# FFN block: activation transposes moved to the DMA queue, and hidden quantisation moved to ScalarE in two halves

A Trainium2 kernel in raw Bass, reviewed for correctness before it was run.

## The reference

~~~python
import numpy as np
import jax
import jax.numpy as jnp
def _softmax(x, axis=-1):
    return jax.nn.softmax(x, axis=axis)
def _gelu(x):
    return jax.nn.gelu(x, approximate=True)
def _silu(x):
    return jax.nn.silu(x)
def _sigmoid(x):
    return jax.nn.sigmoid(x)
def _layernorm(x, axis=-1, eps=1e-05):
    m = jnp.mean(x, axis=axis, keepdims=True)
    v = jnp.var(x, axis=axis, keepdims=True)
    return (x - m) / jnp.sqrt(v + eps)
def _scatter_add(tgt, idx, src, axis=0):
    return tgt.at[idx].add(src)
def _segment_sum(src, seg, n):
    return jax.ops.segment_sum(src, seg, n)
kernel_name = 'mk_flamingo_gated_d1_seqx_r4_8085e8'
def setup_inputs(seed: int=0):
    np.random.seed(seed)
    _w = jnp.asarray
    def _rec_inputs():
        import jax
        import jax.numpy as jnp
        _rk = jax.random.key(seed)
        x = -0.0003929 + 0.9999 * jax.random.normal(jax.random.fold_in(_rk, 1), (32, 100, 512), jnp.float32)
        _lenS = 100 - jax.random.randint(jax.random.fold_in(_rk, 7), (32,), 0, max(1, 100 // 4) + 1, jnp.int32)
        _lenS2 = 361 - jax.random.randint(jax.random.fold_in(_rk, 8), (32,), 0, max(1, 361 // 4) + 1, jnp.int32)
        _ctx_1024P = jax.random.normal(jax.random.fold_in(_rk, 11), (32, 16, 256), jnp.float32)
        _ctx_1024c = jax.random.dirichlet(jax.random.fold_in(_rk, 511), 0.3 * jnp.ones((16,), jnp.float32), (32, 361))
        _ctx_1024t = jnp.einsum('bsk,bkd->bsd', _ctx_1024c, _ctx_1024P)
        _ctx_1024t = _ctx_1024t * jax.lax.rsqrt(jnp.mean(jnp.square(_ctx_1024t)) + 1e-12) * 0.953939
        ctx_1024 = 0.000227908 + 0.99994 * (_ctx_1024t + 0.3 * jax.random.normal(jax.random.fold_in(_rk, 611), (32, 361, 256), jnp.float32))
        _g = jax.random.normal(jax.random.fold_in(_rk, 9001), (2, 1), jnp.float32)
        _g = jnp.sign(_g) * jnp.maximum(jnp.abs(_g), 1.0) + (_g == 0) * 1.0
        g_xattn = _g[0]
        g_ffn = _g[1]
        return (x, ctx_1024, g_xattn, g_ffn)
    x, ctx_1024, g_xattn, g_ffn = _rec_inputs()
    def _L0_xattn_setup():
        import jax, jax.numpy as jnp
        import numpy as np
        EPS = 1e-05
        def rmsnorm(x, g, eps=EPS):
            var = jnp.mean(jnp.square(x), axis=-1, keepdims=True)
            return x * jax.lax.rsqrt(var + eps) * g
        key = jax.random.key(seed)
        ks = jax.random.split(key, 8)
        B, Sq, Skv = (2, 1024, 128)
        dim, cdim, H, D = (512, 256, 16, 128)
        inner = H * D
        s = lambda f: 1.0 / np.sqrt(f)
        return {'hidden_states': jax.random.normal(ks[0], (B, Sq, dim), jnp.float32), 'encoder_hidden_states': jax.random.normal(ks[1], (B, Skv, cdim), jnp.float32), 'Wq': jax.random.normal(ks[2], (dim, inner), jnp.float32) * s(dim), 'Wk': jax.random.normal(ks[3], (cdim, inner), jnp.float32) * s(cdim), 'Wv': jax.random.normal(ks[4], (cdim, inner), jnp.float32) * s(cdim), 'Wo': jax.random.normal(ks[5], (inner, dim), jnp.float32) * s(inner), 'gq': jnp.ones((D,), jnp.float32), 'gk': jnp.ones((D,), jnp.float32)}
    _L0_xattn_all = _L0_xattn_setup()
    _L0_xattn_in = {k: v for k, v in _L0_xattn_all.items() if k in ('Wq', 'Wk', 'Wv', 'Wo', 'gq', 'gk')}
    del _L0_xattn_all
    def _L0_ffn_setup():
        import jax, jax.numpy as jnp
        import numpy as np
        EPS = 1e-05
        def _weight_quant(w):
            scale = jnp.clip(jnp.mean(jnp.abs(w)), EPS, None)
            wq = jnp.clip(jnp.round(w / scale), -1.0, 1.0) * scale
            return w + jax.lax.stop_gradient(wq - w)
        def _act_quant(x):
            scale = 127.0 / jnp.clip(jnp.max(jnp.abs(x), axis=-1, keepdims=True), EPS, None)
            xq = jnp.clip(jnp.round(x * scale), -128.0, 127.0) / scale
            return x + jax.lax.stop_gradient(xq - x)
        def _bitlinear(x, w):
            return jnp.einsum('...i,oi->...o', _act_quant(x), _weight_quant(w))
        key = jax.random.key(seed)
        k1, k2, k3, k4 = jax.random.split(key, 4)
        d_model, d_ffn = (512, 2048)
        B, S = (4, 512)
        x = jax.random.normal(k1, (B, S, d_model), dtype=jnp.float32)
        w_gate = jax.random.normal(k2, (d_ffn, d_model), dtype=jnp.float32) * d_model ** (-0.5)
        w_up = jax.random.normal(k3, (d_ffn, d_model), dtype=jnp.float32) * d_model ** (-0.5)
        w_down = jax.random.normal(k4, (d_model, d_ffn), dtype=jnp.float32) * d_ffn ** (-0.5)
        return {'x': x, 'w_gate': w_gate, 'w_up': w_up, 'w_down': w_down}
    _L0_ffn_all = _L0_ffn_setup()
    _L0_ffn_in = {k: v for k, v in _L0_ffn_all.items() if k in ('w_gate', 'w_up', 'w_down')}
    del _L0_ffn_all
    return {'x': x, 'ctx_1024': ctx_1024, 'g_xattn': g_xattn, 'g_ffn': g_ffn, 'L0_xattn_Wq': _L0_xattn_in['Wq'], 'L0_xattn_Wk': _L0_xattn_in['Wk'], 'L0_xattn_Wv': _L0_xattn_in['Wv'], 'L0_xattn_Wo': _L0_xattn_in['Wo'], 'L0_xattn_gq': _L0_xattn_in['gq'], 'L0_xattn_gk': _L0_xattn_in['gk'], 'L0_ffn_w_gate': _L0_ffn_in['w_gate'], 'L0_ffn_w_up': _L0_ffn_in['w_up'], 'L0_ffn_w_down': _L0_ffn_in['w_down']}
def reference(x, ctx_1024, g_xattn, g_ffn, L0_xattn_Wq, L0_xattn_Wk, L0_xattn_Wv, L0_xattn_Wo, L0_xattn_gq, L0_xattn_gk, L0_ffn_w_gate, L0_ffn_w_up, L0_ffn_w_down):
    import jax
    import jax.numpy as jnp
    def _L0_xattn_ref(hidden_states, encoder_hidden_states, Wq, Wk, Wv, Wo, gq, gk):
        import jax, jax.numpy as jnp
        import numpy as np
        EPS = 1e-05
        def rmsnorm(x, g, eps=EPS):
            var = jnp.mean(jnp.square(x), axis=-1, keepdims=True)
            return x * jax.lax.rsqrt(var + eps) * g
        B, Sq, _ = hidden_states.shape
        Skv = encoder_hidden_states.shape[1]
        D = gq.shape[0]
        H = Wq.shape[1] // D
        scale = 1.0 / np.sqrt(D)
        q = (hidden_states @ Wq).reshape(B, Sq, H, D)
        k = (encoder_hidden_states @ Wk).reshape(B, Skv, H, D)
        v = (encoder_hidden_states @ Wv).reshape(B, Skv, H, D)
        q = rmsnorm(q, gq)
        k = rmsnorm(k, gk)
        scores = jnp.einsum('bqhd,bkhd->bhqk', q, k) * scale
        attn = jax.nn.softmax(scores, axis=-1)
        out = jnp.einsum('bhqk,bkhd->bqhd', attn, v)
        out = out.reshape(B, Sq, H * D)
        return out @ Wo
    def _L0_ffn_ref(x, w_gate, w_up, w_down):
        import jax, jax.numpy as jnp
        import numpy as np
        EPS = 1e-05
        def _weight_quant(w):
            scale = jnp.clip(jnp.mean(jnp.abs(w)), EPS, None)
            wq = jnp.clip(jnp.round(w / scale), -1.0, 1.0) * scale
            return w + jax.lax.stop_gradient(wq - w)
        def _act_quant(x):
            scale = 127.0 / jnp.clip(jnp.max(jnp.abs(x), axis=-1, keepdims=True), EPS, None)
            xq = jnp.clip(jnp.round(x * scale), -128.0, 127.0) / scale
            return x + jax.lax.stop_gradient(xq - x)
        def _bitlinear(x, w):
            return jnp.einsum('...i,oi->...o', _act_quant(x), _weight_quant(w))
        gate = _bitlinear(x, w_gate)
        up = _bitlinear(x, w_up)
        return _bitlinear(jax.nn.silu(gate) * up, w_down)
    x = x + jnp.tanh(g_xattn[0]) * _L0_xattn_ref(_layernorm(x, axis=-1), ctx_1024, L0_xattn_Wq, L0_xattn_Wk, L0_xattn_Wv, L0_xattn_Wo, L0_xattn_gq, L0_xattn_gk)
    x = x + jnp.tanh(g_ffn[0]) * _L0_ffn_ref(_layernorm(x, axis=-1), L0_ffn_w_gate, L0_ffn_w_up, L0_ffn_w_down)
    return x
_drawn_inputs = setup_inputs
def setup_inputs(seed=0):
    import zlib
    import numpy as np
    out = dict(_drawn_inputs(seed))
    spreads = {'L0_xattn_gq': (1.0, 0.2), 'L0_xattn_gk': (1.0, 0.569)}
    factors = {}
    for name, (base, spread) in spreads.items():
        noise = np.random.default_rng([zlib.crc32(name.encode()), seed]).standard_normal(out[name].shape)
        drawn = base * np.exp(spread * noise) if base else spread * noise
        out[name] = jnp.asarray(drawn.astype(out[name].dtype))
    for name, factor in factors.items():
        out[name] = (out[name] * factor).astype(out[name].dtype)
    return out
~~~

## The kernel before

This version passed the check below.

Parts that the change does not touch are left out, as marked.

~~~python
import concourse.bass as bass
from concourse import mybir
from contextlib import ExitStack
F32 = mybir.dt.float32
BF16 = mybir.dt.bfloat16
ALU = mybir.AluOpType
ACT = mybir.ActivationFunctionType
AX_X = mybir.AxisListType.X
EPS = 1e-5
ROUND = 1.5 * 2.0 ** 23
QMAX = 127.0
def started(value):
    return not isinstance(value, int) or value > 0
def product(pe, out, w_hi, w_lo, m_hi, m_lo, first, last):
    pe.matmul(out, w_hi, m_hi, start=first, stop=False)
    pe.matmul(out, w_hi, m_lo, start=False, stop=False)
    return pe.matmul(out, w_lo, m_hi, start=False, stop=last)
def attention_block(nc, x, ctx, g_xattn, wq, wk, wv, wo, gq, gk, x1):
    B, SQ, DM = x.shape
    _, SK, DC = ctx.shape
    D = gq.shape[0]
    INNER = wq.shape[1]
    H = INNER // D
    P = 128
    PAIRS = B // 2
    QT = 2 * SQ
    G = 4
    NG = H // G
    UNITS = 2 * NG
    CM = DM // P
    CC = DC // P
    KVT = -(-SK // P)
    KV = [min(P, SK - t * P) for t in range(KVT)]
    SKP = SK + SK % 2
    SKF = KVT * P
    SQR = -(-SQ // 16) * 16
    NT = DM // P
    TWO = 2
    QD = G // TWO
    YB = NT // TWO
    PIECE = INNER // 2
# ... lines 42 to 81 left out
    AT_FIRST = {k: n for n, k in enumerate(shared_uses(True, False))}
    AT_LOOP = {k: n for n, k in enumerate(shared_uses(False, False))}
    AT_LAST = {k: n for n, k in enumerate(shared_uses(False, True))}
    USES = len(AT_LOOP)
# ... lines 86 to 102 left out
    with ExitStack() as stack:
        def sb(name, shape, dt):
            return stack.enter_context(nc.sbuf_tensor(name, shape, dt))
        def sem(name):
            return stack.enter_context(nc.semaphore(name))
# ... lines 108 to 120 left out
        STAGES = len(slots)
# ... lines 122 to 145 left out
        def bank(name):
            return stack.enter_context(nc.psum_tensor(name, [P, 512], F32))
# ... lines 148 to 177 left out
        for w, hi, lo, n in ((wk, wk_hi, wk_lo, CC), (wq, wq_hi, wq_lo, CM), (wv, wv_hi, wv_lo, CC)):
# ... lines 179 to 181 left out
            if hi is wk_hi:
                WK_PIECES = len(pieces)
            if hi is wq_hi:
                WQ_PIECES = len(pieces)
        wo_heads = wo.rearrange("(h p) n -> p h n", p=P)
        PER = PIECE // DM
# ... lines 188 to 272 left out
        def _(eng):
# ... lines 274 to 293 left out
            def scores(i, u, h):
# ... lines 295 to 301 left out
                product(pe, score_ps[h % 2][0:SQ, 0:SK], qT_hi[:, g, h, qs], qT_lo[:, g, h, qs],
                        kT[:, b, 0, h, 0:SK], kT[:, b, 1, h, 0:SK], True, True).then_inc(scored, 1)
            def mixed(i, u, c):
                v = u % UNITS
# ... lines 306 to 315 left out
            def turn_ctx(i, b, c):
# ... lines 317 to 322 left out
                last.then_inc(shared_done, 1)
            def turn_x(i, b):
                ps = shared_bank(i, ("x", b))
                eng.wait_ge(xhat_ready, (i + 1) * 2 + b + 1)
# ... lines 327 to 464 left out
        def _(eng):
# ... lines 466 to 477 left out
            def softmax_exp(i, u, h):
# ... lines 479 to 481 left out
                act.activation(prob[:, b, h, :], score_ps[h % 2][0:SQ, 0:SK], ACT.Exp, bias=nbias[:, b, h:h + 1],
                               scale=qrs[:, v // 2 % 2, r:r + 1], accum_out=den[:, b, h:h + 1]).then_inc(exp_done, 1)
            def probs_hi(i, u, h):
                b = u % 2
# ... lines 486 to 488 left out
                act.activation(psplit[0:SQ, h // TWO, 0, h % TWO, 0:SK], prob[:, b, h, :], ACT.Copy,
                               scale=rden[:, b, h:h + 1]).then_inc(p_hi_done, 1)
            def mixed_hi(i, u, c):
                n, k = use(i, ("m", u, c))
# ... lines 493 to 499 left out
            def turn_x_hi(i, b):
                n, k = use(i, ("x", b))
                eng.wait_ge(shared_done, n + 1)
                copy(xT_hi[:, :, b * SQ:(b + 1) * SQ],
                     shared_ps[k][:, 0:CM * SQ].rearrange("p (c q) -> p c q", c=CM)).then_inc(xT_hi_done, 1)
            def queries_square(i, u, k):
                n, p = use(i, ("q", u, k))
# ... lines 507 to 510 left out
            def queries_hi(i, u, k):
# ... lines 512 to 514 left out
                ps = shared_ps[p][:, 0:TWO * QT].rearrange("p (h q) -> p h q", h=TWO)
                act.activation(qT_hi[:, g, heads, :], ps, ACT.Copy, scale=gqk[:, 0:1]).then_inc(q_hi_done, 1)
            def heads_out_hi(i, u, k):
                n, p = use(i, ("o", u, k))
# ... lines 519 to 604 left out
            eng.wait_ge(small_in, 48)
            act.activation(gate[:, :], g_row[:, 2:3], ACT.Tanh).then_inc(gate_ready, 1)
            for b in range(2):
                turn_ctx_hi(-1, b, 0), turn_ctx_hi(-1, b, 1)
# ... lines 609 to 636 left out
        def _(eng):
# ... lines 638 to 640 left out
            def sum_keys(i, u, t):
                k = (u + t) % 2
                eng.wait_ge(ksq_done, tile(i, u, t) + 1)
                dve.tensor_reduce(kss[0:KV[t], k, :], ksq[0:KV[t], k, :].rearrange("p (h d) -> p h d", h=G),
                                  AX_X, ALU.add).then_inc(kss_done, 1)
            def scale_keys(i, u, t):
                k, n = (u + t) % 2, tile(i, u, t)
# ... lines 648 to 651 left out
                dve.tensor_tensor(khat[0:KV[t], k, :].rearrange("p (h d) -> p h d", h=G),
                                  keys_ps[k][0:KV[t], :].rearrange("p (h d) -> p h d", h=G),
                                  rs, ALU.mult).then_inc(khat_done, 1)
            def row_max(i, u, h):
                b = u % 2
                eng.wait_ge(scored, head(i, u, h) + 1)
                dve.tensor_reduce(nmax[:, b, h:h + 1], score_ps[h % 2][0:SQ, 0:SK], AX_X, ALU.max,
                                  negate=True).then_inc(nmax_done, 1)
            def row_bias(i, u, h):
                v = u % UNITS
# ... lines 662 to 665 left out
                dve.tensor_tensor(nbias[:, b, h:h + 1], nmax[:, b, h:h + 1], qrs[:, v // 2 % 2, r:r + 1],
                                  ALU.mult).then_inc(nbias_done, 1)
            def row_sum(i, u, h):
                b = u % 2
                eng.wait_ge(exp_done, head(i, u, h) + 1)
                dve.reciprocal(rden[:, b, h:h + 1], den[:, b, h:h + 1]).then_inc(rden_done, 1)
            def probs_lo(i, u, h):
                b = u % 2
                eng.wait_ge(p_hi_done, head(i, u, h) + 1)
                dve.scalar_tensor_tensor(out=psplit[0:SQ, h // TWO, 1, h % TWO, 0:SK], in0=prob[:, b, h, :],
                                         scalar=rden[:, b, h:h + 1], in1=psplit[0:SQ, h // TWO, 0, h % TWO, 0:SK],
                                         op0=ALU.mult, op1=ALU.subtract).then_inc(p_lo_done, 1)
            def mixed_lo(i, u, c):
                n, k = use(i, ("m", u, c))
                eng.wait_ge(u_hi_done, i * (UNITS * CC) + (u * CC + c + 1))
                cols = slice((u % 2) * SQ, (u % 2 + 1) * SQ)
                low(uT_lo[:, c, :, cols], shared_ps[k][:, 0:G * SQ].rearrange("p (h q) -> p h q", h=G),
                    uT_hi[:, c, :, cols]).then_inc(shared_free, 1)
            def turn_ctx_lo(i, b, c):
                n, k = use(i, ("ctx", b, c))
# ... lines 686 to 688 left out
            def turn_x_lo(i, b):
# ... lines 690 to 692 left out
                low(xT_lo[:, :, cols], shared_ps[k][:, 0:CM * SQ].rearrange("p (c q) -> p c q", c=CM),
                    xT_hi[:, :, cols]).then_inc(shared_free, 1)
            def x_stats(i, b):
                eng.wait_ge(x_in[b], (i + 2) * 16)
                dve.bn_stats(ln_st[:, b, :], xin[:, b, :]).then_inc(ln_st_done, 1)
                eng.wait_ge(ln_st_done, (i + 1) * 2 + b + 1)
                eng.sem_inc(dve_passed, 1)
                dve.bn_aggr(ln_mv[:, b, :], ln_st[:, b, :]).then_inc(ln_mv_done, 1)
            def layernorm(i, b):
                eng.wait_ge(ln_rstd_done, (i + 1) * 2 + b + 1)
                dve.tensor_scalar(xin[:, b, :], xin[:, b, :], ln_mv[:, b, 0:1], ln_rstd[:, b:b + 1],
                                  ALU.subtract, ALU.mult).then_inc(xhat_ready, 1)
            def queries_lo(i, u, k):
                n, p = use(i, ("q", u, k))
                g, heads = (u + 3) // 2 % 2, slice(k * TWO, (k + 1) * TWO)
                eng.wait_ge(q_hi_done, i * (NG * QD) + ((u + 3) // 2 * QD + k + 1))
                dve.scalar_tensor_tensor(out=qT_lo[:, g, heads, :],
                                         in0=shared_ps[p][:, 0:TWO * QT].rearrange("p (h q) -> p h q", h=TWO),
                                         scalar=gqk[:, 0:1], in1=qT_hi[:, g, heads, :], op0=ALU.mult,
                                         op1=ALU.subtract).then_inc(shared_free, 1)
            def query_squares_out(i, u):
# ... lines 714 to 717 left out
                dve.tensor_scalar(qvar[:, :], shared_ps[k][0:SQ, 0:2 * G], D * EPS, None,
                                  ALU.add).then_inc(shared_free, 1)
            def heads_out_lo(i, u, k):
                n, p = use(i, ("o", u, k))
# ... lines 722 to 729 left out
            def residual(i, b):
                eng.wait_ge(y_turned, i * 2 + (b + 1))
                eng.wait_ge(xres_in[b], i * 16 + 16)
                dve.scalar_tensor_tensor(out=xres[:, b, :], in0=y_ps[b][0:SQ, :], scalar=gate[0:SQ, 0:1],
                                         in1=xres[:, b, :], op0=ALU.mult,
                                         op1=ALU.add).then_inc(y_added, 1)
            def first_turn(i, u):
                sum_keys(i, u + 2, 0), scale_keys(i, u + 2, 0), sum_keys(i, u + 2, 1)
# ... lines 738 to 747 left out
            def two_turns(i, u, last):
# ... lines 749 to 828 left out
                if v == UNITS:
                    residual(i, 0), residual(i, 1)
            eng.sem_inc(y_added, 1)
            x_stats(-1, 0), x_stats(-1, 1)
            layernorm(-1, 0), layernorm(-1, 1)
            eng.wait_ge(small_in, 48)
            dve.tensor_tensor(gqk[:, :], g_row[:, 0:1], g_row[:, 1:2], ALU.mult).then_inc(gqk_ready, 1)
            for b in range(2):
                turn_ctx_lo(-1, b, 0), turn_ctx_lo(-1, b, 1)
# ... lines 838 to 862 left out
            with eng.Fori(0, PAIRS - 1) as i:
                for u in range(1, UNITS, 2):
                    two_turns(i, u, False)
            for u in range(1, UNITS, 2):
                two_turns(PAIRS - 1, u, True)
        @block.gpsimd
        def _(eng):
            pool = nc.gpsimd
            def key_scale(i, u, t):
                k, n = (u + t) % 2, tile(i, u, t)
                eng.wait_ge(kss_done, n + 1)
                eng.sem_inc(pool_passed, 1)
                pool.tensor_scalar(kvar[0:KV[t], k, :], kss[0:KV[t], k, :], 1.0 / D, EPS,
                                   ALU.mult, ALU.add).then_inc(kvar_done, 1)
                eng.wait_ge(kvar_done, n + 1)
                pool.tensor_tensor(krs[0:KV[t], k, :], kvar[0:KV[t], k, :], minus_half[0:KV[t], 0:G],
# ... lines 879 to 888 left out
            def deviation(i, b):
                n = (i + 1) * 2 + b + 1
                eng.wait_ge(ln_mv_done, n)
                eng.sem_inc(pool_passed, 1)
                pool.tensor_scalar(ln_var[:, b:b + 1], ln_mv[:, b, 1:2], EPS, None,
                                   ALU.add).then_inc(ln_var_done, 1)
                eng.wait_ge(ln_var_done, n)
                pool.tensor_tensor(ln_rstd[:, b:b + 1], ln_var[:, b:b + 1], minus_half[0:SQ, 0:1],
                                   ALU.pow).then_inc(ln_rstd_done, 1)
            def split_ctx(i, b, t):
                if t == 0:
                    eng.wait_ge(ctx_in[b], (i + 2) * 32)
                    eng.sem_inc(pool_passed, 1)
                    if not (isinstance(i, int) and i < 0):
                        eng.wait_ge(shared_done, use(i, ("m", UNITS - 2 + b, CC - 1))[0] + 1)
                        eng.sem_inc(pool_passed, 1)
                raw = ctx_raw[0:KV[t], b, t, :]
                pool.tensor_copy(nat_hi[0:KV[t], b, t, :], raw).then_inc(nat_hi_done, 1)
# ... lines 907 to 912 left out
            def two_turns(i, u, last):
# ... lines 914 to 937 left out
                if new_ctx:
                    split_ctx(i, 1, 0), split_ctx(i, 1, 1), split_ctx(i, 1, 2)
            pool.memset(ident[:, :], 0.0).then_inc(ident_zero, 1)
            pool.memset(ones[:, :], 1.0).then_inc(consts_ready, 1)
            pool.memset(minus_half[:, :], -0.5).then_inc(consts_ready, 1)
            pool.memset(ksplit[:, KVT - 1, :, :], 0.0).then_inc(consts_ready, 1)
            eng.wait_ge(ident_zero, 1)
            pool.affine_select(out=ident[:, :], in_=ident[:, :], compare_op=ALU.not_equal, fill=1.0, base=0,
                               pattern=[[-1, P]], channel_multiplier=1).then_inc(consts_ready, 1)
            pool.memset(zeros[:, :], 0.0).then_inc(p_zero, 1)
            pool.memset(psplit[:, :, :, :, :], 0.0).then_inc(p_zero, 1)
            eng.wait_ge(p_zero, 2)
            eng.wait_ge(consts_ready, 4)
            eng.sem_inc(consts_ready, 1)
            deviation(-1, 0), deviation(-1, 1)
            for b in range(2):
# ... lines 954 to 961 left out
            with eng.Fori(0, PAIRS - 1) as i:
                for u in range(1, UNITS, 2):
                    two_turns(i, u, False)
            for u in range(1, UNITS, 2):
                two_turns(PAIRS - 1, u, True)
def ffn_block(nc, x1, g_ffn, w_gate, w_up, w_down, out):
    TOK, DM = x1.shape
    F = w_gate.shape[0]
    P = 128
    TILES = TOK // P
    CM, FT = DM // P, F // P
    CH = 512
    FC = F // CH
    OB = CH // P
    HB = 2 * OB
    HG = FT // HB
    AC = 4
    WIDE = FT * DM
    assert TOK % P == 0 and TILES % 2 == 1 and TILES > 3 and HG == 2
    TURNS = (TILES - 3) // 2
    with ExitStack() as stack:
        def sb(name, shape, dt):
            return stack.enter_context(nc.sbuf_tensor(name, shape, dt))
        def sem(name):
            return stack.enter_context(nc.semaphore(name))
        gT, uT = sb("gT", [P, CM, F], BF16), sb("upT", [P, CM, F], BF16)
        dT = sb("dT", [P, FT, DM], BF16)
        raw = [sb("g_raw", [P, FT, DM], F32), sb("u_raw", [P, FT, DM], F32), sb("d_raw", [P, CM, F], F32)]
        flat = [r[:, :, :].rearrange("p t n -> p (t n)") for r in raw]
        ident, ones = sb("ident2", [P, P], F32), sb("ones2", [P, P], F32)
        minus_half = sb("minus_half2", [P, 1], F32)
        gate = sb("gate2", [P, 2], F32)
        asum = sb("asum", [P, 3 * AC], F32)
        wtot, wscale, winv = sb("wtot", [P, 3], F32), sb("wscale", [P, 3], F32), sb("winv", [P, 3], F32)
        gdown = sb("gdown", [P, 1], F32)
        xin, xres = sb("xin2", [P, 2, DM], F32), sb("xres2", [P, 2, DM], F32)
        xq = sb("xq", [P, DM], F32)
        xqT = sb("xqT", [P, 2, CM, P], BF16)
        st, mv, var, rstd = sb("st", [P, 6], F32), sb("mv", [P, 2], F32), sb("var", [P, 1], F32), sb("rstd", [P, 1], F32)
        xmax, xstep, xinv = sb("xmax", [P, 1], F32), sb("xstep", [P, 1], F32), sb("xinv", [P, 1], F32)
        gus = sb("gus", [P, 2, 2], F32)
        sil = sb("sil", [P, 2, CH], F32)
        hid = sb("hid", [P, 2, F], F32)
        hmaxs, hmax, hinv = sb("hmaxs", [P, FC], F32), sb("hmax", [P, 1], F32), sb("hinv", [P, 1], F32)
        hstep, ds = sb("hstep", [P, 1], F32), sb("down_scale", [P, 2], F32)
        hq = sb("hq", [P, 2, F], BF16)
        hT = sb("hT", [P, 2, FT, P], BF16)
        def bank(name, dt=F32):
            return stack.enter_context(nc.psum_tensor(name, [P, 2048 // mybir.dt.size(dt)], dt))
        gate_ps, up_ps = [bank(f"gate_ps{n}") for n in range(2)], [bank(f"up_ps{n}") for n in range(2)]
        x_ps, down_ps = bank("x_ps"), [bank(f"down_ps{n}") for n in range(2)]
        small_in, gate_ready, consts_ready, ident_zero = (
            sem(n) for n in ("small2_in", "gate2_ready", "consts2_ready", "ident2_zero"))
        pool_passed, dve_passed, sp_passed = sem("pool2_passed"), sem("dve2_passed"), sem("sp2_passed")
        w_in = [sem(f"wf_in{n}") for n in range(6)]
        abs_done, total_done, wtot_done, wscale_done, winv_done, gdown_done = (
            sem(n) for n in ("abs_done", "total_done", "wtot_done", "wscale_done", "winv_done", "gdown_done"))
        clipped, tern, w_turned, w_ready = sem("clipped"), sem("tern"), sem("w_turned"), sem("w_ready")
        xin_in, xres_in, out_done = ([sem(f"{n}{k}") for k in range(2)] for n in ("xin2_in", "xres2_in", "out_done"))
        st_done, mv_done, var_done, rstd_done, xhat_done = (
            sem(n) for n in ("st_done", "mv_done", "var_done", "rstd_done", "xhat2_done"))
        xmax_done, xstep_done, xinv_done, gus_done, xq_done, xq_turned, xqT_done = (
            sem(n) for n in ("xmax_done", "xstep_done", "xinv_done", "gus_done", "xq_done", "xq_turned", "xqT_done"))
        gate_done, up_done, sil_done, hid_done = (sem(n) for n in ("gate_done", "up_done", "sil_done", "hid_done"))
        hmaxs_done, hmax_done, hstep_done, hinv_done, ds_done, hq_done, hq_cast = (
            sem(n) for n in ("hmaxs_done", "hmax_done", "hstep_done", "hinv_done", "ds_done", "hq_done", "hq_cast"))
        down_done, res_done = (sem(n) for n in ("down_done", "res_done"))
        hT_in = [sem(f"hT_in{n}") for n in range(2)]
        def steps(eng, step):
            with eng.Fori(0, TURNS) as j:
                for s in range(2):
                    step(j * 2 + s, s, True, True)
            for t in range(2 * TURNS, TILES):
                step(t, t % 2, t + 1 < TILES, t + 2 < TILES)
        block = stack.enter_context(nc.Block())
        @block.sync
        def _(sp):
            sp.dma_start(gate[:, 0:1], g_ffn.partition_broadcast(P)).then_inc(small_in, 16)
            def load(t, s, dst, done):
                sp.dma_start(dst[:, s, :], x1[bass.ds(t * P, P), :]).then_inc(done[s], 16)
            def turn_hidden(t, s):
                sp.wait_ge(hq_cast, t + 1)
                sp.sem_inc(sp_passed, 1)
                sp.dma_start_transpose(hT[:, s, :, :], hq[:, s, :]).then_inc(hT_in[s], 16)
            def step(t, s, ahead1, ahead2):
                if ahead2 and not (isinstance(t, int) and t + 3 >= TILES):
                    sp.wait_ge(xq_done, t + 2)
                    load(t + 3, 1 - s, xin, xin_in)
                if ahead1:
                    turn_hidden(t + 1, 1 - s)
                sp.wait_ge(res_done, t + 2)
                sp.dma_start(out[bass.ds(t * P, P), :], xres[:, s, :]).then_inc(out_done[s], 16)
                if ahead2:
                    sp.wait_ge(out_done[s], (t - s) * 8 + 16)
                    load(t + 2, s, xres, xres_in)
            for w, src in enumerate((w_gate, w_up, w_down)):
                tiles = src.rearrange("(t p) n -> p t n", p=P)
                half = raw[w].shape[1] // 2
                for a in range(2):
                    rows = slice(a * half, (a + 1) * half)
                    sp.dma_start(raw[w][:, rows, :], tiles[:, rows, :]).then_inc(w_in[2 * w + a], 16)
                if w == 0:
                    for t in range(2):
                        load(t, t, xin, xin_in), load(t, t, xres, xres_in)
            sp.wait_ge(xq_done, 1)
            load(2, 0, xin, xin_in)
            turn_hidden(0, 0)
            steps(sp, step)
            sp.wait_ge(out_done[0], (TILES + 1) // 2 * 16)
            sp.wait_ge(out_done[1], TILES // 2 * 16)
        @block.gpsimd
        def _(eng):
            pool = nc.gpsimd
            pool.memset(ident[:, :], 0.0).then_inc(ident_zero, 1)
            pool.memset(ones[:, :], 1.0).then_inc(consts_ready, 1)
            pool.memset(minus_half[:, :], -0.5).then_inc(consts_ready, 1)
            eng.wait_ge(ident_zero, 1)
            pool.affine_select(out=ident[:, :], in_=ident[:, :], compare_op=ALU.not_equal, fill=1.0, base=0,
                               pattern=[[-1, P]], channel_multiplier=1).then_inc(consts_ready, 1)
            def deviation(t):
                eng.wait_ge(mv_done, t + 1)
                eng.sem_inc(pool_passed, 1)
                pool.tensor_scalar(var[:, :], mv[:, 1:2], EPS, None, ALU.add).then_inc(var_done, 1)
                eng.wait_ge(var_done, t + 1)
                pool.tensor_tensor(rstd[:, :], var[:, :], minus_half[:, :], ALU.pow).then_inc(rstd_done, 1)
            def step(t, s, ahead1, ahead2):
                if ahead2 and not (isinstance(t, int) and t + 3 >= TILES):
                    deviation(t + 3)
            deviation(0), deviation(1), deviation(2)
            steps(eng, step)
        @block.tensor
        def _(eng):
            pe = nc.tensor
            eng.wait_ge(consts_ready, 3)
            def total(w):
                cols = slice(w * AC, (w + 1) * AC)
                eng.wait_ge(abs_done, (w + 1) * AC)
                if w > 0:
                    eng.wait_ge(wtot_done, w)
                pe.matmul(down_ps[0][:, cols], ones[:, :], asum[:, cols], start=True, stop=True).then_inc(total_done, 1)
            total(0), total(1)
            n = 0
            for w in range(3):
                if w == 1:
                    total(2)
                eng.wait_ge(tern, w + 1)
                for a in range(CM if w < 2 else FT):
                    for o in range(0, FT if w < 2 else CM, OB):
                        if started(n - 1):
                            eng.wait_ge(w_ready, n - 1)
                        for k in range(OB):
                            last = pe.transpose(gate_ps[n % 2][:, k * P:(k + 1) * P],
                                                raw[w][:, o + k, a * P:(a + 1) * P], ident[:, :])
                        last.then_inc(w_turned, 1)
                        n += 1
            def turn_x(t, s):
                eng.wait_ge(xq_done, t + 1)
                if started(t):
                    eng.wait_ge(xqT_done, t)
                for c in range(CM):
                    last = pe.transpose(x_ps[:, c * P:(c + 1) * P], xq[:, c * P:(c + 1) * P], ident[:, :])
                last.then_inc(xq_turned, 1)
            def gate_up(t, s):
                eng.wait_ge(xqT_done, t + 1)
                for f in range(FC):
                    for w, ps, free, done in ((gT, gate_ps, sil_done, gate_done), (uT, up_ps, hid_done, up_done)):
                        if started(t * FC + (f - 1)):
                            eng.wait_ge(free, t * FC + (f - 1))
                        for c in range(CM):
                            last = pe.matmul(ps[f % 2][:, :], xqT[:, s, c, :], w[:, c, f * CH:(f + 1) * CH],
                                             start=c == 0, stop=c == CM - 1)
                        last.then_inc(done, 1)
            def down(t, s):
                eng.wait_ge(res_done, t + 1)
                eng.wait_ge(hT_in[s], (t - s) * 8 + 16)
                for f in range(FT):
                    last = pe.matmul(down_ps[s][:, :], hT[:, s, f, :], dT[:, f, :], start=f == 0, stop=f == FT - 1)
                last.then_inc(down_done, 1)
            def step(t, s, ahead1, ahead2):
                if ahead1:
                    gate_up(t + 1, 1 - s)
                if ahead2:
                    turn_x(t + 2, s)
                down(t, s)
            turn_x(0, 0)
            eng.wait_ge(w_ready, 3 * WIDE // CH)
            gate_up(0, 0)
            turn_x(1, 1)
            steps(eng, step)
        @block.scalar
        def _(eng):
            act = nc.scalar
            eng.wait_ge(small_in, 16)
            act.activation(gate[:, 1:2], gate[:, 0:1], ACT.Tanh).then_inc(gate_ready, 1)
            piece = WIDE // AC
            def abs_sums(w):
                for a in range(AC):
                    k = w * AC + a
                    if a % (AC // 2) == 0:
                        eng.wait_ge(w_in[2 * w + a // (AC // 2)], 16)
                    if started(k - 1):
                        eng.wait_ge(abs_done, k - 1)
                    act.activation(hid[:, k % 2, 0:piece], flat[w][:, a * piece:(a + 1) * piece], ACT.Abs,
                                   accum_out=asum[:, k:k + 1]).then_inc(abs_done, 1)
            abs_sums(0), abs_sums(1)
            n = 0
            for w in range(3):
                if w == 1:
                    abs_sums(2)
                for a in range(CM if w < 2 else FT):
                    for o in range(0, FT if w < 2 else CM, OB):
                        eng.wait_ge(w_turned, n + 1)
                        dst = (gT, uT, dT)[w][:, a, o * P:(o + OB) * P]
                        act.activation(dst, gate_ps[n % 2][:, :], ACT.Copy, bias=-ROUND).then_inc(w_ready, 1)
                        n += 1
            def turn_x(t, s):
                eng.wait_ge(xq_turned, t + 1)
                act.activation(xqT[:, s, :, :], x_ps[:, :].rearrange("p (c q) -> p c q", c=CM), ACT.Copy,
                               bias=-ROUND).then_inc(xqT_done, 1)
            def gate_up(t, s):
                eng.wait_ge(gus_done, t + 1)
                for f in range(FC):
                    eng.wait_ge(gate_done, t * FC + (f + 1))
                    if started(t * FC + (f - 1)):
                        eng.wait_ge(hid_done, t * FC + (f - 1))
                    act.activation(sil[:, f % 2, :], gate_ps[f % 2][:, :], ACT.Silu,
                                   scale=gus[:, s, 0:1]).then_inc(sil_done, 1)
            def cast_hidden(t, s):
                eng.wait_ge(hq_done, t + 1)
                act.activation(hq[:, s, :], hid[:, s, :], ACT.Copy, bias=-ROUND).then_inc(hq_cast, 1)
            def step(t, s, ahead1, ahead2):
                if ahead1:
                    gate_up(t + 1, 1 - s)
                if ahead2:
                    turn_x(t + 2, s)
                if ahead1:
                    cast_hidden(t + 1, 1 - s)
            turn_x(0, 0)
            gate_up(0, 0)
            turn_x(1, 1)
            cast_hidden(0, 0)
            steps(eng, step)
        @block.vector
        def _(eng):
            dve = nc.vector
            def x_stats(t, s):
                eng.wait_ge(xin_in[s], (t - s) * 8 + 16)
                dve.bn_stats(st[:, :], xin[:, s, :]).then_inc(st_done, 1)
                eng.wait_ge(st_done, t + 1)
                eng.sem_inc(dve_passed, 1)
                dve.bn_aggr(mv[:, :], st[:, :]).then_inc(mv_done, 1)
            def x_quant(t, s):
                eng.wait_ge(rstd_done, t + 1)
                dve.tensor_scalar(xin[:, s, :], xin[:, s, :], mv[:, 0:1], rstd[:, 0:1],
                                  ALU.subtract, ALU.mult).then_inc(xhat_done, 1)
                eng.wait_ge(xhat_done, t + 1)
                dve.tensor_reduce(xmax[:, :], xin[:, s, :], AX_X, ALU.max,
                                  apply_absolute_value=True).then_inc(xmax_done, 1)
                eng.wait_ge(xmax_done, t + 1)
                dve.tensor_scalar(xstep[:, :], xmax[:, :], EPS, 1.0 / QMAX, ALU.max, ALU.mult).then_inc(xstep_done, 1)
                eng.wait_ge(xstep_done, t + 1)
                dve.reciprocal(xinv[:, :], xstep[:, :]).then_inc(xinv_done, 1)
                dve.tensor_scalar(gus[:, s, :], wscale[:, 0:2], xstep[:, 0:1], None, ALU.mult).then_inc(gus_done, 1)
                eng.wait_ge(xinv_done, t + 1)
                if started(t):
                    eng.wait_ge(xq_turned, t)
                dve.tensor_scalar(xq[:, :], xin[:, s, :], xinv[:, 0:1], ROUND, ALU.mult, ALU.add).then_inc(xq_done, 1)
            def hidden(t, s):
                eng.wait_ge(gus_done, t + 1)
                for f in range(FC):
                    cols = slice(f * CH, (f + 1) * CH)
                    eng.wait_ge(up_done, t * FC + (f + 1))
                    eng.wait_ge(sil_done, t * FC + (f + 1))
                    dve.scalar_tensor_tensor(out=hid[:, s, cols], in0=up_ps[f % 2][:, :], scalar=gus[:, s, 1:2],
                                             in1=sil[:, f % 2, :], op0=ALU.mult, op1=ALU.mult).then_inc(hid_done, 1)
                    eng.wait_ge(hid_done, t * FC + (f + 1))
                    dve.tensor_reduce(hmaxs[:, f:f + 1], hid[:, s, cols], AX_X, ALU.max,
                                      apply_absolute_value=True).then_inc(hmaxs_done, 1)
            def hidden_quant(t, s):
                eng.wait_ge(hmaxs_done, (t + 1) * FC)
                dve.tensor_reduce(hmax[:, :], hmaxs[:, :], AX_X, ALU.max).then_inc(hmax_done, 1)
                eng.wait_ge(hmax_done, t + 1)
                dve.tensor_scalar(hstep[:, :], hmax[:, :], EPS, 1.0 / QMAX, ALU.max, ALU.mult).then_inc(hstep_done, 1)
                eng.wait_ge(hstep_done, t + 1)
                dve.reciprocal(hinv[:, :], hstep[:, :]).then_inc(hinv_done, 1)
                dve.tensor_scalar(ds[:, s:s + 1], hstep[:, :], gdown[:, 0:1], None, ALU.mult).then_inc(ds_done, 1)
                eng.wait_ge(hinv_done, t + 1)
                dve.tensor_scalar(hid[:, s, :], hid[:, s, :], hinv[:, 0:1], ROUND,
                                  ALU.mult, ALU.add).then_inc(hq_done, 1)
            def residual(t, s):
                eng.wait_ge(down_done, t + 1)
                eng.wait_ge(ds_done, t + 1)
                eng.wait_ge(xres_in[s], (t - s) * 8 + 16)
                dve.scalar_tensor_tensor(out=xres[:, s, :], in0=down_ps[s][:, :], scalar=ds[:, s:s + 1],
                                         in1=xres[:, s, :], op0=ALU.mult, op1=ALU.add).then_inc(res_done, 1)
            def step(t, s, ahead1, ahead2):
                if ahead2:
                    x_quant(t + 2, s)
                if ahead1:
                    hidden(t + 1, 1 - s)
                    hidden_quant(t + 1, 1 - s)
                if ahead2 and not (isinstance(t, int) and t + 3 >= TILES):
                    x_stats(t + 3, 1 - s)
                residual(t, s)
            def ternary(w):
                one = slice(w, w + 1)
                eng.wait_ge(total_done, w + 1)
                dve.tensor_reduce(wtot[:, one], down_ps[0][:, w * AC:(w + 1) * AC], AX_X,
                                  ALU.add).then_inc(res_done if w == 2 else wtot_done, 1)
                if w == 2:
                    eng.wait_ge(res_done, 1)
                else:
                    eng.wait_ge(wtot_done, w + 1)
                dve.tensor_scalar(wscale[:, one], wtot[:, one], 1.0 / (F * DM), EPS,
                                  ALU.mult, ALU.max).then_inc(wscale_done, 1)
                eng.wait_ge(wscale_done, w + 1)
                dve.reciprocal(winv[:, one], wscale[:, one]).then_inc(winv_done, 1)
                eng.wait_ge(winv_done, w + 1)
                dve.tensor_scalar(flat[w], flat[w], winv[:, one], -1.0, ALU.mult, ALU.max).then_inc(clipped, 1)
                eng.wait_ge(clipped, w + 1)
                dve.tensor_scalar(flat[w], flat[w], 1.0, ROUND, ALU.min, ALU.add).then_inc(tern, 1)
            ternary(0)
            x_stats(0, 0)
# ... lines 1285 to 1288 left out
            eng.wait_ge(gate_ready, 1)
            dve.tensor_scalar(gdown[:, :], wscale[:, 2:3], gate[:, 1:2], None, ALU.mult).then_inc(gdown_done, 1)
            x_quant(1, 1)
            eng.wait_ge(gdown_done, 1)
# ... lines 1293 to 1296 left out
def build(nc, x, ctx, g_xattn, g_ffn, wq, wk, wv, wo, gq, gk, w_gate, w_up, w_down, out):
    B, SQ, DM = x.shape
    x1 = nc.dram_tensor("x1_rows", [B * SQ, DM], F32, kind="Internal").ap()
    attention_block(nc, x, ctx, g_xattn, wq, wk, wv, wo, gq, gk, x1)
    ffn_block(nc, x1, g_ffn, w_gate, w_up, w_down, out.rearrange("b s d -> (b s) d"))
_INS = ["x", "ctx_1024", "g_xattn", "g_ffn", "L0_xattn_Wq", "L0_xattn_Wk", "L0_xattn_Wv", "L0_xattn_Wo",
        "L0_xattn_gq", "L0_xattn_gk", "L0_ffn_w_gate", "L0_ffn_w_up", "L0_ffn_w_down"]
def kernel(**inputs):
    import numpy as np
    import concourse.bacc as bacc
    from concourse.bass_utils import run_bass_kernel_spmd
    nc = bacc.Bacc("TRN2", target_bir_lowering=False, num_devices=1)
    arrays, args = {}, []
    for name in _INS:
        a = np.ascontiguousarray(inputs[name])
        arrays[f"in_{name}"] = a
        args.append(nc.dram_tensor(f"in_{name}", a.shape, mybir.dt.from_np(a.dtype), kind="ExternalInput").ap())
    out = nc.dram_tensor("out", inputs["x"].shape, F32, kind="ExternalOutput").ap()
# ... lines 1315 to 1318 left out
~~~

## The change

The change takes the per-tile input transposes off TensorE and out of PSUM: ScalarE casts the quantised rows to bf16 in `xqb`, and a DMA transpose fills `xqT`. It also moves the scale-and-round of the hidden row from VectorE to ScalarE. The hidden row is handled in two halves, so the transpose of the first half can start while the second half is still being cast. TensorE and VectorE should both get shorter steps.

~~~diff
--- before.py
+++ after.py
@@ -974,8 +974,9 @@
     FC = F // CH
     OB = CH // P
     HB = 2 * OB
     HG = FT // HB
+    HALF = HB * P
     AC = 4
     WIDE = FT * DM
     assert TOK % P == 0 and TILES % 2 == 1 and TILES > 3 and HG == 2
     TURNS = (TILES - 3) // 2
@@ -995,22 +996,23 @@
         wtot, wscale, winv = sb("wtot", [P, 3], F32), sb("wscale", [P, 3], F32), sb("winv", [P, 3], F32)
         gdown = sb("gdown", [P, 1], F32)
         xin, xres = sb("xin2", [P, 2, DM], F32), sb("xres2", [P, 2, DM], F32)
         xq = sb("xq", [P, DM], F32)
+        xqb = sb("xqb", [P, DM], BF16)
         xqT = sb("xqT", [P, 2, CM, P], BF16)
         st, mv, var, rstd = sb("st", [P, 6], F32), sb("mv", [P, 2], F32), sb("var", [P, 1], F32), sb("rstd", [P, 1], F32)
         xmax, xstep, xinv = sb("xmax", [P, 1], F32), sb("xstep", [P, 1], F32), sb("xinv", [P, 1], F32)
         gus = sb("gus", [P, 2, 2], F32)
         sil = sb("sil", [P, 2, CH], F32)
         hid = sb("hid", [P, 2, F], F32)
-        hmaxs, hmax, hinv = sb("hmaxs", [P, FC], F32), sb("hmax", [P, 1], F32), sb("hinv", [P, 1], F32)
+        hmaxs, hmax, hinv = sb("hmaxs", [P, FC], F32), sb("hmax", [P, 1], F32), sb("hinv", [P, 2], F32)
         hstep, ds = sb("hstep", [P, 1], F32), sb("down_scale", [P, 2], F32)
         hq = sb("hq", [P, 2, F], BF16)
         hT = sb("hT", [P, 2, FT, P], BF16)
         def bank(name, dt=F32):
             return stack.enter_context(nc.psum_tensor(name, [P, 2048 // mybir.dt.size(dt)], dt))
         gate_ps, up_ps = [bank(f"gate_ps{n}") for n in range(2)], [bank(f"up_ps{n}") for n in range(2)]
-        x_ps, down_ps = bank("x_ps"), [bank(f"down_ps{n}") for n in range(2)]
+        down_ps = [bank(f"down_ps{n}") for n in range(2)]
         small_in, gate_ready, consts_ready, ident_zero = (
             sem(n) for n in ("small2_in", "gate2_ready", "consts2_ready", "ident2_zero"))
         pool_passed, dve_passed, sp_passed = sem("pool2_passed"), sem("dve2_passed"), sem("sp2_passed")
         w_in = [sem(f"wf_in{n}") for n in range(6)]
@@ -1019,10 +1021,11 @@
         clipped, tern, w_turned, w_ready = sem("clipped"), sem("tern"), sem("w_turned"), sem("w_ready")
         xin_in, xres_in, out_done = ([sem(f"{n}{k}") for k in range(2)] for n in ("xin2_in", "xres2_in", "out_done"))
         st_done, mv_done, var_done, rstd_done, xhat_done = (
             sem(n) for n in ("st_done", "mv_done", "var_done", "rstd_done", "xhat2_done"))
-        xmax_done, xstep_done, xinv_done, gus_done, xq_done, xq_turned, xqT_done = (
-            sem(n) for n in ("xmax_done", "xstep_done", "xinv_done", "gus_done", "xq_done", "xq_turned", "xqT_done"))
+        xmax_done, xstep_done, xinv_done, gus_done, xq_done, xq_cast = (
+            sem(n) for n in ("xmax_done", "xstep_done", "xinv_done", "gus_done", "xq_done", "xq_cast"))
+        xqT_in = [sem(f"xqT_in{s}") for s in range(2)]
         gate_done, up_done, sil_done, hid_done = (sem(n) for n in ("gate_done", "up_done", "sil_done", "hid_done"))
         hmaxs_done, hmax_done, hstep_done, hinv_done, ds_done, hq_done, hq_cast = (
             sem(n) for n in ("hmaxs_done", "hmax_done", "hstep_done", "hinv_done", "ds_done", "hq_done", "hq_cast"))
         down_done, res_done = (sem(n) for n in ("down_done", "res_done"))
@@ -1039,15 +1042,23 @@
             sp.dma_start(gate[:, 0:1], g_ffn.partition_broadcast(P)).then_inc(small_in, 16)
             def load(t, s, dst, done):
                 sp.dma_start(dst[:, s, :], x1[bass.ds(t * P, P), :]).then_inc(done[s], 16)
             def turn_hidden(t, s):
-                sp.wait_ge(hq_cast, t + 1)
+                for a in range(2):
+                    sp.wait_ge(hq_cast, t * 2 + (a + 1))
+                    sp.sem_inc(sp_passed, 1)
+                    sp.dma_start_transpose(hT[:, s, a * HB:(a + 1) * HB, :],
+                                           hq[:, s, a * HALF:(a + 1) * HALF]).then_inc(hT_in[s], 16)
+            def turn_x(t, s):
+                sp.wait_ge(xq_cast, t + 1)
                 sp.sem_inc(sp_passed, 1)
-                sp.dma_start_transpose(hT[:, s, :, :], hq[:, s, :]).then_inc(hT_in[s], 16)
+                sp.dma_start_transpose(xqT[:, s, :, :], xqb[:, :]).then_inc(xqT_in[s], 16)
             def step(t, s, ahead1, ahead2):
                 if ahead2 and not (isinstance(t, int) and t + 3 >= TILES):
                     sp.wait_ge(xq_done, t + 2)
                     load(t + 3, 1 - s, xin, xin_in)
+                if ahead2:
+                    turn_x(t + 2, s)
                 if ahead1:
                     turn_hidden(t + 1, 1 - s)
                 sp.wait_ge(res_done, t + 2)
                 sp.dma_start(out[bass.ds(t * P, P), :], xres[:, s, :]).then_inc(out_done[s], 16)
@@ -1064,8 +1075,10 @@
                     for t in range(2):
                         load(t, t, xin, xin_in), load(t, t, xres, xres_in)
             sp.wait_ge(xq_done, 1)
             load(2, 0, xin, xin_in)
+            turn_x(0, 0)
+            turn_x(1, 1)
             turn_hidden(0, 0)
             steps(sp, step)
             sp.wait_ge(out_done[0], (TILES + 1) // 2 * 16)
             sp.wait_ge(out_done[1], TILES // 2 * 16)
@@ -1113,17 +1126,10 @@
                             last = pe.transpose(gate_ps[n % 2][:, k * P:(k + 1) * P],
                                                 raw[w][:, o + k, a * P:(a + 1) * P], ident[:, :])
                         last.then_inc(w_turned, 1)
                         n += 1
-            def turn_x(t, s):
-                eng.wait_ge(xq_done, t + 1)
-                if started(t):
-                    eng.wait_ge(xqT_done, t)
-                for c in range(CM):
-                    last = pe.transpose(x_ps[:, c * P:(c + 1) * P], xq[:, c * P:(c + 1) * P], ident[:, :])
-                last.then_inc(xq_turned, 1)
             def gate_up(t, s):
-                eng.wait_ge(xqT_done, t + 1)
+                eng.wait_ge(xqT_in[s], (t - s) * 8 + 16)
                 for f in range(FC):
                     for w, ps, free, done in ((gT, gate_ps, sil_done, gate_done), (uT, up_ps, hid_done, up_done)):
                         if started(t * FC + (f - 1)):
                             eng.wait_ge(free, t * FC + (f - 1))
@@ -1132,22 +1138,19 @@
                                              start=c == 0, stop=c == CM - 1)
                         last.then_inc(done, 1)
             def down(t, s):
                 eng.wait_ge(res_done, t + 1)
-                eng.wait_ge(hT_in[s], (t - s) * 8 + 16)
                 for f in range(FT):
+                    if f % HB == 0:
+                        eng.wait_ge(hT_in[s], (t - s) * 16 + 16 * (f // HB + 1))
                     last = pe.matmul(down_ps[s][:, :], hT[:, s, f, :], dT[:, f, :], start=f == 0, stop=f == FT - 1)
                 last.then_inc(down_done, 1)
             def step(t, s, ahead1, ahead2):
                 if ahead1:
                     gate_up(t + 1, 1 - s)
-                if ahead2:
-                    turn_x(t + 2, s)
                 down(t, s)
-            turn_x(0, 0)
             eng.wait_ge(w_ready, 3 * WIDE // CH)
             gate_up(0, 0)
-            turn_x(1, 1)
             steps(eng, step)
         @block.scalar
         def _(eng):
             act = nc.scalar
@@ -1173,12 +1176,13 @@
                         eng.wait_ge(w_turned, n + 1)
                         dst = (gT, uT, dT)[w][:, a, o * P:(o + OB) * P]
                         act.activation(dst, gate_ps[n % 2][:, :], ACT.Copy, bias=-ROUND).then_inc(w_ready, 1)
                         n += 1
-            def turn_x(t, s):
-                eng.wait_ge(xq_turned, t + 1)
-                act.activation(xqT[:, s, :, :], x_ps[:, :].rearrange("p (c q) -> p c q", c=CM), ACT.Copy,
-                               bias=-ROUND).then_inc(xqT_done, 1)
+            def cast_x(t, s, before):
+                eng.wait_ge(xq_done, t + 1)
+                if before:
+                    eng.wait_ge(xqT_in[1 - s], (t - 1 - (1 - s)) * 8 + 16)
+                act.activation(xqb[:, :], xq[:, :], ACT.Copy, bias=-ROUND).then_inc(xq_cast, 1)
             def gate_up(t, s):
                 eng.wait_ge(gus_done, t + 1)
                 for f in range(FC):
                     eng.wait_ge(gate_done, t * FC + (f + 1))
@@ -1186,20 +1190,25 @@
                         eng.wait_ge(hid_done, t * FC + (f - 1))
                     act.activation(sil[:, f % 2, :], gate_ps[f % 2][:, :], ACT.Silu,
                                    scale=gus[:, s, 0:1]).then_inc(sil_done, 1)
             def cast_hidden(t, s):
-                eng.wait_ge(hq_done, t + 1)
-                act.activation(hq[:, s, :], hid[:, s, :], ACT.Copy, bias=-ROUND).then_inc(hq_cast, 1)
+                eng.wait_ge(hinv_done, t + 1)
+                for a in range(2):
+                    cols = slice(a * HALF, (a + 1) * HALF)
+                    act.activation(hid[:, s, cols], hid[:, s, cols], ACT.Copy, bias=ROUND,
+                                   scale=hinv[:, s:s + 1]).then_inc(hq_done, 1)
+                    eng.wait_ge(hq_done, t * 2 + (a + 1))
+                    act.activation(hq[:, s, cols], hid[:, s, cols], ACT.Copy, bias=-ROUND).then_inc(hq_cast, 1)
             def step(t, s, ahead1, ahead2):
                 if ahead1:
                     gate_up(t + 1, 1 - s)
                 if ahead2:
-                    turn_x(t + 2, s)
+                    cast_x(t + 2, s, True)
                 if ahead1:
                     cast_hidden(t + 1, 1 - s)
-            turn_x(0, 0)
+            cast_x(0, 0, False)
+            cast_x(1, 1, True)
             gate_up(0, 0)
-            turn_x(1, 1)
             cast_hidden(0, 0)
             steps(eng, step)
         @block.vector
         def _(eng):
@@ -1223,9 +1232,9 @@
                 dve.reciprocal(xinv[:, :], xstep[:, :]).then_inc(xinv_done, 1)
                 dve.tensor_scalar(gus[:, s, :], wscale[:, 0:2], xstep[:, 0:1], None, ALU.mult).then_inc(gus_done, 1)
                 eng.wait_ge(xinv_done, t + 1)
                 if started(t):
-                    eng.wait_ge(xq_turned, t)
+                    eng.wait_ge(xq_cast, t)
                 dve.tensor_scalar(xq[:, :], xin[:, s, :], xinv[:, 0:1], ROUND, ALU.mult, ALU.add).then_inc(xq_done, 1)
             def hidden(t, s):
                 eng.wait_ge(gus_done, t + 1)
                 for f in range(FC):
@@ -1242,13 +1251,10 @@
                 dve.tensor_reduce(hmax[:, :], hmaxs[:, :], AX_X, ALU.max).then_inc(hmax_done, 1)
                 eng.wait_ge(hmax_done, t + 1)
                 dve.tensor_scalar(hstep[:, :], hmax[:, :], EPS, 1.0 / QMAX, ALU.max, ALU.mult).then_inc(hstep_done, 1)
                 eng.wait_ge(hstep_done, t + 1)
-                dve.reciprocal(hinv[:, :], hstep[:, :]).then_inc(hinv_done, 1)
+                dve.reciprocal(hinv[:, s:s + 1], hstep[:, :]).then_inc(hinv_done, 1)
                 dve.tensor_scalar(ds[:, s:s + 1], hstep[:, :], gdown[:, 0:1], None, ALU.mult).then_inc(ds_done, 1)
-                eng.wait_ge(hinv_done, t + 1)
-                dve.tensor_scalar(hid[:, s, :], hid[:, s, :], hinv[:, 0:1], ROUND,
-                                  ALU.mult, ALU.add).then_inc(hq_done, 1)
             def residual(t, s):
                 eng.wait_ge(down_done, t + 1)
                 eng.wait_ge(ds_done, t + 1)
                 eng.wait_ge(xres_in[s], (t - s) * 8 + 16)
~~~

## The check

The check is the build for the chip, then a run in the instruction-level simulator with its race detector on. The run must end, and the outputs must be finite and agree with the reference within bounds. The ways it can end:

A. it passes
B. a data race: two accesses to the same memory (SBUF, PSUM or DRAM) that nothing orders, a PSUM bank conflict among them
C. a semaphore race: a wait that different increments can meet, or an increment or clear that is not ordered with a wait and can change what the wait sees
D. deadlock or hang: instructions wait on each other for ever, whether the build finds the cycle, the simulator stops, or the run times out
E. NaN or inf turns up in an output or on the way
F. wrong values: finite, but they differ from the reference by more than the check allows
G. a read of memory that was never written or still holds another tile's data, or an access out of bounds
H. the build refuses the kernel: no space, an operand or instruction that the hardware rules do not allow, or a check of the builder such as low-precision accumulation
I. the chip stops the program with an error

## The review, before the run

Numbers used: TOK = 3200, TILES = 25, TURNS = 11, CM = 4, FT = 16, HB = 8, HALF = 1024.

**`hT_in[s]`, the place that deserves the least trust.** `turn_hidden` now issues two transposes per tile, and both do `.then_inc(hT_in[s], 16)`. Between them SP waits only for `hq_cast` at `t * 2 + 2`, which is ScalarE's second cast. It does not wait for the first DMA to land, so both can be in flight together.

TensorE waits in `down` for `(t - s) * 16 + 16 * (f // HB + 1)`. For t = 0 that is 16 before f = 0 and 32 before f = 8. The wait for 32 is sound, because only both full sets reach it. The wait for 16 is meant to mean "half 0 has landed", but increments of half 1 count toward it too.

The Trainium skill's page on DMA says that DMAs of one issuing engine need not complete in order. It also says that two in flight on one semaphore can satisfy the earlier wait too soon. Nothing orders the second DMA after TensorE's first wait.

The older code avoids this pattern. `w_in` has six semaphores, one per half of each weight. `xin_in`, `xres_in` and `out_done` are split by parity. The attention block's `small_in` is only waited at its full 48. If the detector treated the queue as FIFO this would pass, but that style suggests it does not.

**`xqT_in[s]`.** There is one DMA per tile of a parity, and the wait `(t - s) * 8 + 16` is the exact running total. Tile t+2's DMA needs `xq_cast` from `cast_x(t+2)`. On ScalarE that follows `gate_up(t+1)`, which saw `gate_done` from TensorE after TensorE's `gate_up(t)`. So the next increment comes after the wait, and the overwrite of `xqT[:, s]` comes after its readers. Safe.

**`xqb`, one buffer.** `cast_x` waits `xqT_in[1 - s]` at `(t - 1 - (1 - s)) * 8 + 16`. For t = 1 that is 16. For t = 24 it is 192 = 12 × 16, for odd tiles 1 to 23. Safe.

**`xq`.** VectorE waits `xq_cast >= t` before overwriting it. Safe.

**`hid` in place.** ScalarE starts after `hinv_done`, which follows every `hmaxs` reduction. The next VectorE writer, `hidden(t+2)`, waits `sil_done` from a ScalarE instruction after `cast_hidden(t)`. ScalarE's own read after write waits `hq_done` at `t * 2 + (a + 1)`. Safe.

**`hinv[:, s]`.** It has two slots, and the same `sil_done` chain protects reuse. Safe.

**`hq` and `hT` reuse.** `cast_hidden(t+2)` needs `hinv_done` t+3, which VectorE produces after `residual(t)`. That needs `down_done`, which follows the full wait on `hT_in`. Safe.

**Deadlock.** The prologue runs SP `turn_x(0,0)`, `turn_x(1,1)`, `turn_hidden(0,0)` and ScalarE `cast_x(0)`, `cast_x(1)`, `gate_up(0)`. `x_quant(1,1)` precedes the wait on `gdown_done` and needs from ScalarE only `xq_cast` 1. In a step, SP issues `load(t+3)` before it blocks on `xq_cast` t+3, so `x_stats(t+3)` is fed. No cycle found, the tail steps 22 to 24 included.

**Layout and space.** The [P, 1024] to [P, 8, P] and [P, 512] to [P, 4, P] transposes keep the block layout of the earlier [P, 2048] call. All transposes come from SP, so there is one stream. SBUF grows by about 1 KiB to roughly 194 KiB, within the 208 KiB usable; PSUM drops by one bank.

**Numerics.** `Copy` with `scale=hinv` and `bias=ROUND` gives the same nearest-integer rounding as before, up to near-ties. Values up to 127 are exact in bf16.

Chances: A 23%, B 8%, C 61%, D 2%, E 1%, F 2%, G 1%, H 2%, I 0%.

Forecast: C

## The result

The version failed with a semaphore race.

~~~text
SemaphoreRace: PE (I-6308) waits for semaphore $219 hT_in0 >= 16, which can be met by SP (I-5781) (incremented it to 16) and also by SP (I-5784) (incremented it to 32): on hardware the wait may pass after either.
~~~

## The repair

A later version passed the same check. Against the failing version:

~~~diff
--- before.py
+++ after.py
@@ -1023,37 +1023,37 @@
         st_done, mv_done, var_done, rstd_done, xhat_done = (
             sem(n) for n in ("st_done", "mv_done", "var_done", "rstd_done", "xhat2_done"))
         xmax_done, xstep_done, xinv_done, gus_done, xq_done, xq_cast = (
             sem(n) for n in ("xmax_done", "xstep_done", "xinv_done", "gus_done", "xq_done", "xq_cast"))
         xqT_in = [sem(f"xqT_in{s}") for s in range(2)]
         gate_done, up_done, sil_done, hid_done = (sem(n) for n in ("gate_done", "up_done", "sil_done", "hid_done"))
         hmaxs_done, hmax_done, hstep_done, hinv_done, ds_done, hq_done, hq_cast = (
             sem(n) for n in ("hmaxs_done", "hmax_done", "hstep_done", "hinv_done", "ds_done", "hq_done", "hq_cast"))
         down_done, res_done = (sem(n) for n in ("down_done", "res_done"))
-        hT_in = [sem(f"hT_in{n}") for n in range(2)]
+        hT_in = [[sem(f"hT_in{s}{a}") for a in range(2)] for s in range(2)]
         def steps(eng, step):
             with eng.Fori(0, TURNS) as j:
                 for s in range(2):
                     step(j * 2 + s, s, True, True)
             for t in range(2 * TURNS, TILES):
                 step(t, t % 2, t + 1 < TILES, t + 2 < TILES)
         block = stack.enter_context(nc.Block())
         @block.sync
         def _(sp):
             sp.dma_start(gate[:, 0:1], g_ffn.partition_broadcast(P)).then_inc(small_in, 16)
             def load(t, s, dst, done):
                 sp.dma_start(dst[:, s, :], x1[bass.ds(t * P, P), :]).then_inc(done[s], 16)
             def turn_hidden(t, s):
                 for a in range(2):
                     sp.wait_ge(hq_cast, t * 2 + (a + 1))
                     sp.sem_inc(sp_passed, 1)
                     sp.dma_start_transpose(hT[:, s, a * HB:(a + 1) * HB, :],
-                                           hq[:, s, a * HALF:(a + 1) * HALF]).then_inc(hT_in[s], 16)
+                                           hq[:, s, a * HALF:(a + 1) * HALF]).then_inc(hT_in[s][a], 16)
             def turn_x(t, s):
                 sp.wait_ge(xq_cast, t + 1)
                 sp.sem_inc(sp_passed, 1)
                 sp.dma_start_transpose(xqT[:, s, :, :], xqb[:, :]).then_inc(xqT_in[s], 16)
             def step(t, s, ahead1, ahead2):
                 if ahead2 and not (isinstance(t, int) and t + 3 >= TILES):
                     sp.wait_ge(xq_done, t + 2)
                     load(t + 3, 1 - s, xin, xin_in)
                 if ahead2:
@@ -1135,19 +1135,19 @@
                             eng.wait_ge(free, t * FC + (f - 1))
                         for c in range(CM):
                             last = pe.matmul(ps[f % 2][:, :], xqT[:, s, c, :], w[:, c, f * CH:(f + 1) * CH],
                                              start=c == 0, stop=c == CM - 1)
                         last.then_inc(done, 1)
             def down(t, s):
                 eng.wait_ge(res_done, t + 1)
                 for f in range(FT):
                     if f % HB == 0:
-                        eng.wait_ge(hT_in[s], (t - s) * 16 + 16 * (f // HB + 1))
+                        eng.wait_ge(hT_in[s][f // HB], (t - s) * 8 + 16)
                     last = pe.matmul(down_ps[s][:, :], hT[:, s, f, :], dT[:, f, :], start=f == 0, stop=f == FT - 1)
                 last.then_inc(down_done, 1)
             def step(t, s, ahead1, ahead2):
                 if ahead1:
                     gate_up(t + 1, 1 - s)
                 down(t, s)
             eng.wait_ge(w_ready, 3 * WIDE // CH)
             gate_up(0, 0)
             steps(eng, step)
~~~

## Why

**The fault.** In the failing version `turn_hidden` runs `for a in range(2):` and issues one transpose per half. Both transposes end in `.then_inc(hT_in[s], 16)`. Between them SP waits only for `sp.wait_ge(hq_cast, t * 2 + (a + 1))`, which is ScalarE's cast of the second half. Nothing there waits for the first transpose to land.

TensorE's `down` reads half 0 behind `eng.wait_ge(hT_in[s], (t - s) * 16 + 16 * (f // HB + 1))` at f = 0. It reads half 1 behind the same line at f = 8.

**The arithmetic of the message.** For s = 0 the wait value is 16 only when t = 0 and f = 0; at t = 0, f = 8 it is already 32. So the named wait is the first one of `down(0, 0)`. The first two increments of `hT_in[0]` come from `turn_hidden(0, 0)` in SP's prologue. Its a = 0 transpose brings the counted total to 16 and its a = 1 transpose brings it to 32. These match the two SP instructions in the message.

The second transpose does not depend on TensorE having passed its first wait. After the first transpose SP waits only for `hq_cast` at 2, which ScalarE supplies in `cast_hidden(0, 0)`. The two transposes can therefore be in flight together, and increments from either count toward 16.

Code order allows both to be issued before TensorE reaches that wait. Before `down(t)`, TensorE runs `gate_up(t + 1)`, whose f = 2 gate product waits for `sil_done` at `(t + 1) * FC + 1`. ScalarE issues that `Silu` after both casts of `cast_hidden(t)`. So when TensorE reaches its first `hT_in` wait, SP may already have issued both halves.

The later increments are not a further candidate. `turn_hidden(2, 0)` needs `hq_cast` at 5, from `cast_hidden(2)`. On ScalarE that follows `gate_up(2)`, whose inputs TensorE produces only after `down(0)`. The wait at 32 is sound too, since only both full sets of increments reach it.

The pattern repeats on every trip. At t = 2 the first wait is 48, while the two halves bring the total to 48 and 64. The message shows only the first case.

**The repair.** All three changed lines belong to it.

- The allocation becomes `[[sem(f"hT_in{s}{a}") for a in range(2)] for s in range(2)]`, one semaphore per parity and half.
- The increment becomes `.then_inc(hT_in[s][a], 16)`.
- The wait becomes `eng.wait_ge(hT_in[s][f // HB], (t - s) * 8 + 16)`.

Each semaphore now receives 16 once per tile of its parity. The wait is the exact running total: 16 at t = 0, 32 at t = 2, and 208 = 13 × 16 at t = 24. The next increment of the same semaphore is tile t + 2's, which the chain above places after `down(t)`.

This cures the fault and does not merely quiet the check, because half 0's count can now come only from half 0's transpose. The rest of the printed repair is unchanged context. The casts, `xqT_in`, `xqb` and `hinv` stay as they were, and the later version passed with them.

A smaller change would be one wait at `(t - s) * 16 + 32` before f = 0, on the old semaphores. It would give up the early start on half 0 (not run).

**What stays open.** No run shows whether stale data was actually read in the failing version. The skill's measurement of two DMAs on one semaphore is not stated to be of transposes.

## On a chip

Yes, it can do harm: on a chip the wait for 16 may be filled partly by the second transpose's increments, so TensorE could multiply half 0 of `hT` before it has all landed, giving wrong output without an error. This rests on the Trainium skill's page on DMA, which says that a DMA's increments arrive engine by engine and reports stale reads when two DMAs in flight shared one semaphore; no chip run of this kernel is shown.

## The review in hindsight

The review was right in both cause and letter. The deciding step was to ask what else could reach the threshold: "The wait for 16 is meant to mean "half 0 has landed", but increments of half 1 count toward it too", followed by "Nothing orders the second DMA after TensorE's first wait". It also separated the wait for 32, which is sound, from the wait for 16, which is not.

It left 23% on a pass, on the thought that the detector might treat the queue as FIFO. The skill rules out FIFO completion on the chip, and the tool's message shows that the detector does not assume it either.

One step would have sharpened the case. The `sil_done` wait inside TensorE's `gate_up(t + 1)` lies after both casts on ScalarE, so both transposes may already be issued by the time `down(t)` waits. The places the review closed, such as `xqT_in`, `xqb` and the in-place `hid`, stand unchanged in the version that passed.

## What to carry to other kernels

When one DMA is split into pieces so that a consumer can start early, check every wait at a partial count: if a later piece can be issued before that wait passes and while an earlier piece is still in flight, its increments can meet it. The issuing queue does not help, since its DMAs need not complete in order. Give each piece that is waited for on its own and can be in flight together with another its own semaphore, or wait only for the full total, and then check that the next increment of the same semaphore cannot meet the wait.
